# A change to a kernel

A Trainium2 kernel in raw Bass. Each change is traced through the code before it is run; then its result is given, and at the end why.

## The inputs

From the reference program:

~~~python
kernel_name = 'mk_flamingo_gated_d1_seqx_r4_957b65'
~~~

The reference program's inputs, by name, type and shape:

~~~text
x: float32 [4, 512, 512]
ctx_2048: float32 [4, 1601, 512]
g_xattn: float32 [1]
g_ffn: float32 [1]
L0_xattn_q_w: float32 [512, 512]
L0_xattn_q_b: float32 [512]
L0_xattn_k_w: float32 [512, 512]
L0_xattn_k_b: float32 [512]
L0_xattn_v_w: float32 [512, 512]
L0_xattn_v_b: float32 [512]
L0_xattn_k_img_w: float32 [512, 512]
L0_xattn_k_img_b: float32 [512]
L0_xattn_v_img_w: float32 [512, 512]
L0_xattn_v_img_b: float32 [512]
L0_xattn_o_w: float32 [512, 512]
L0_xattn_o_b: float32 [512]
L0_xattn_norm_q_w: float32 [512]
L0_xattn_norm_k_w: float32 [512]
L0_xattn_norm_k_img_w: float32 [512]
L0_ffn_w_gate: float32 [512, 8]
L0_ffn_w_gate_up: float32 [8, 512, 512]
L0_ffn_w_down: float32 [8, 256, 512]
L0_ffn_w_sh_gate_up: float32 [512, 2048]
L0_ffn_w_sh_down: float32 [1024, 512]
~~~

## The kernel

This version passes the check below. Parts that the changes do not touch are left out, as marked.

~~~python
import numpy as np
from contextlib import ExitStack
import concourse.bass as bass
from concourse import mybir
F32 = mybir.dt.float32
F32R = mybir.dt.float32r
U32 = mybir.dt.uint32
ACT = mybir.ActivationFunctionType
ALU = mybir.AluOpType
AX = mybir.AxisListType
NB = 4
D = 512
LQ = 512
NTXT, NIMG = 1344, 257
NK = NTXT + NIMG
NKP = NK + 1
NKT = 13
# ... lines 18 to 20 left out
NE = 8
NG = 4 * NB
NT = 4 * NB
CAP = NB * LQ
# ... lines 25 to 31 left out
def program(nc, ap, ctx):
    pe, dve, act, pool, sp = nc.tensor, nc.vector, nc.scalar, nc.gpsimd, nc.sync
    def sem(name):
        return ctx.enter_context(nc.semaphore(name))
    def sb(stack, name, shape, dt):
        return stack.enter_context(nc.sbuf_tensor(name, shape, dt))
    def mm3(out, ah, al, bh, bl, first, last):
        pe.matmul(out, ah, bh, start=first, stop=False)
        pe.matmul(out, ah, bl, start=False, stop=False)
        return pe.matmul(out, al, bh, start=False, stop=last)
    ps = ctx.enter_context(nc.psum_tensor("ps", [128, 8, 512], F32))
    KHd = nc.dram_tensor("KHd", (D, NCOL), F32).ap()
    KLd = nc.dram_tensor("KLd", (D, NCOL), F32).ap()
    Vd = nc.dram_tensor("Vd", (NCOL, D), F32).ap()
    QHd = nc.dram_tensor("QHd", (NB, D, LQ), F32).ap()
# ... lines 47 to 54 stand in the diff
    gin = sb(ctx, "gin", [128, 2], F32)
    st3 = sb(ctx, "st3", [128, NT, 12], F32)
    Kst = [sb(ctx, "Kst0", [128, 4, NKP], F32R)]
    Qst = [sb(ctx, "Qst0", [128, 4, LQ], F32R)]
    kflat = Kst[0][:].rearrange("p a b -> p (a b)")
    def in_kst0(at, k, n):
        return kflat[:, at:at + k * n].rearrange("p (k n) -> p k n", k=k)
# ... lines 62 to 69 stand in the diff
    s_wq, s_wt, s_wi = sem("s_wq"), [sem(f"s_wt{i}") for i in range(2)], [sem(f"s_wi{i}") for i in range(2)]
    s_bq, s_bt, s_bi = sem("s_bq"), sem("s_bt"), sem("s_bi")
    s_ob = sem("s_ob")
# ... lines 73 to 81 left out
    p_tr, a_tr, d_tr = sem("p_tr"), sem("a_tr"), sem("d_tr")
# ... lines 83 to 90 left out
    s_mrow = [sem(f"s_mrow{i}") for i in range(2)]
    s_ind1, s_wo = sem("s_ind1"), sem("s_wo")
    p_ra, d_ra = sem("p_ra"), sem("d_ra")
    d_mx, a_mh = sem("d_mx"), sem("a_mh")
    d_add = sem("d_add")
    p_sc, a_exp = sem("p_sc"), sem("a_exp")
    p_pv, p_tot = sem("p_pv"), sem("p_tot")
# ... lines 98 to 105 stand in the diff
    d_rs, a_rs = sem("d_rs"), sem("a_rs")
    s_gu = sem("s_gu")
    a_early, d_early = sem("a_early"), sem("d_early")
# ... lines 109 to 137 left out
    LAG = 3
    NIT = NU + LAG + 1
    MM, TR = [], [("x", 0)]
# ... lines 141 to 146 left out
    NMM, NTR = len(MM), len(TR)
    mm_no = {x: n for n, x in enumerate(MM)}
    tr_no = {x: n for n, x in enumerate(TR)}
# ... lines 150 to 161 left out
    CH = [(0, 448), (448, 896), (896, NTXT), (NTXT, NKP)]
    def max_order():
        blocks = [(j, qt) for j in range(4) for qt in range(4)]
        long = [(c, *x) for c in (0, 1) for x in blocks]
        short = [(c, *x) for c in (2, 3) for x in blocks]
        order = long[:14]
        for i in range(18):
            order += [short[i], long[14 + i]]
# ... lines 170 to 176 stand in the diff
    Kst.append(sb(p2, "Kst1", [128, 4, NKP], F32R))
    Vg = [sb(p2, "Vg0", [128, NKT, 128], F32)]
    ones = sb(p2, "ones", [128, 32], F32)
    P = [sb(p2, f"P{i}", [128, 4, LQ], F32) for i in range(4)]
    fill = sb(p2, "fill", [128, 88], F32)
    Qst.append(sb(p2, "Qst1", [128, 4, LQ], F32R))
    Vg.append(sb(p2, "Vg1", [128, NKT, 128], F32))
    Qst.append(sb(p2, "Qst2", [128, 4, LQ], F32R))
    sacc = sb(p2, "sacc", [128, 4, LQ], F32)
    aTh = sb(p2, "aTh", [128, 4, LQ], F32R)
    aTl = sb(p2, "aTl", [128, 4, LQ], F32R)
    Woh = sb(p2, "Woh", [128, 4, D], F32R)
# ... lines 189 to 195 stand in the diff
    sb(p2w, "front", [128, 4 * NKP + 2 * NKT * 128 + 32 + 4 * 4 * LQ + 88 + 3 * 4 * LQ], F32)
    wo = sb(p2w, "wo", [128, 4, D], F32)
    p2w.close()
# ... lines 199 to 222 left out
    qxflat = Qst[0][:].rearrange("p a b -> p (a b)")
# ... lines 224 to 230 left out
    def all_projected(engine):
        engine.wait_ge(p_mm, NMM)
        engine.wait_ge(d_mm, NMM)
        engine.wait_ge(p_tr, NTR)
        engine.wait_ge(a_tr, NTR)
        engine.wait_ge(d_tr, NTR)
# ... lines 237 to 240 left out
    def load_keys(G, part, rows=(0, 1, 2), first=0, last=1280):
        s, t0, i0 = G % 2, TEXT_AT[G // 4], IMAGE_AT[G // 4]
        pieces = [(first, last, t0 + first)] if part == 0 else [(1280, NTXT, t0 + 1280), (NTXT, NK, i0), (NK, NKP, i0 + NIMG - 1)]
        for r in rows:
            p0, d = 32 * r, (KHd, KHd, KLd)[r]
            for c0, c1, at in pieces:
                sp.dma_start(Kst[s][p0:p0 + 32, :, c0:c1].bitcast(F32), head_rows(d, G, at, at + c1 - c0),
                             allow_slow_non_contiguous=c1 - c0 == 1).then_inc(s_key[s][part], 16)
    def load_queries(G):
        for p0, d in ((0, QHd), (32, QLd), (64, QHd)):
            sp.dma_start(Qst[G % 3][p0:p0 + 32].bitcast(F32), head_rows(d[G // 4], G, 0, LQ)).then_inc(s_qry[G % 3], 16)
    def load_values(G):
# ... lines 253 to 255 left out
        sp.dma_start(Vg[s][:, 0:10, :], Vd[t0:t0 + 1280, rows].rearrange("(t p) d -> p t d", p=128)).then_inc(s_val[s], 16)
        sp.dma_start(Vg[s][0:64, 10, :], Vd[t0 + 1280:t0 + NTXT, rows]).then_inc(s_val[s], 16)
        sp.dma_start(Vg[s][64:128, 10, :], Vd[i0:i0 + 64, rows]).then_inc(s_val[s], 16)
        sp.dma_start(Vg[s][:, 11, :], Vd[i0 + 64:i0 + 192, rows]).then_inc(s_val[s], 16)
        sp.dma_start(Vg[s][0:65, 12, :], Vd[i0 + 192:i0 + NIMG, rows]).then_inc(s_val[s], 16)
    def store_mrow(G):
        sp.wait_ge(a_mh, G + 1)
        sp.dma_start(Qst[G % 3][96:98].bitcast(F32), mrh[:].bitcast(F32)).then_inc(s_mrow[G % 2], 16)
        sp.wait_ge(d_ra, rows_ra(G) + 1)
        sp.dma_start(Qst[G % 3][98:100].bitcast(F32), mrl[:].bitcast(F32)).then_inc(s_mrow[G % 2], 16)
    def sp_project():
# ... lines 267 to 274 left out
        def load_chunk(n):
            c0, c1 = chunk_cols(n)
# ... lines 277 to 279 left out
        def store_queries(k):
            s, b, c0 = k % 2, k // 4, 128 * (k % 4)
# ... lines 282 to 286 left out
        def store_keys(n):
            c0, c1 = chunk_cols(n)
# ... lines 289 to 355 left out
    def pe_transposed(src, rows, n):
        bank = tr_bank(n)
# ... lines 358 to 360 left out
        for g in range(4):
            ins = pe.transpose(ps[:, bank, 128 * g:128 * g + rows], src[:, 128 * g:128 * g + 128], ident[:rows, :rows])
        ins.then_inc(p_tr, 1)
    def pe_max_unit(G, m, r, bank):
        c, j, qt = ORDER_MAX[m]
        c0, c1 = CH[c]
        pe.matmul(ps[:, bank, 0:c1 - c0], Qst[G % 3][0:96, j, 128 * qt:128 * qt + 128], Kst[G % 2][0:96, j, c0:c1],
                  start=True, stop=True).then_inc(p_ra, 1)
    def pe_mrow(bank):
        for qt in range(4):
            ins = pe.transpose(ps[0:8, bank, 128 * qt:128 * qt + 128], mx[:, qt].rearrange("p k j -> p (k j)"), ident[:])
        ins.then_inc(p_ra, 1)
    def pe_project():
# ... lines 374 to 376 left out
        def project(item, rows, ah, al, wh, wl):
# ... lines 378 to 380 left out
            for kk in range(4):
# ... lines 382 to 384 left out
                ins = mm3(ps[:rows, 2 + m % 4, :], ah[:, kk, :], al[:, kk, :], wh[:, kk, :], wl[:, kk, :], kk == 0, kk == 3)
            ins.then_inc(p_mm, 1)
        def project_keys(u, kv):
            n, rows = u // 2, tile_rows(u)
            c0 = 128 * (u % 2)
# ... lines 390 to 396 left out
        ra = 0
        def units(i, part):
            nonlocal ra
            first, last = units_behind(i - LAG - 1), units_behind(i - LAG)
            for r in range(first, last):
                if (r - first) != part:
                    continue
                if ra == 0:
                    pe.wait_ge(s_key[0][0], 48)
                    pe.wait_ge(s_qry[0], 48)
                    pe.wait_ge(a_tr, TR4)
                    pe.wait_ge(d_tr, TR4)
                if ra == 14:
                    pe.wait_ge(s_key[0][1], 144)
                if ra >= 2:
                    pe.wait_ge(d_ra, ra - 1)
                pe_max_unit(0, ra, ra, ra % 2)
                ra += 1
# ... lines 415 to 448 left out
    def act_project():
# ... lines 450 to 456 left out
        def chunk_high(n):
            c0, c1 = chunk_cols(n)
# ... lines 459 to 485 left out
        def k_high(u):
            n, rows, c0 = u // 2, tile_rows(u), 128 * (u % 2)
# ... lines 488 to 535 left out
    def dve_max_unit(m, ra, bank):
        c, j, qt = ORDER_MAX[m]
        c0, c1 = CH[c]
        out = mp[:, 4 * qt + j, c:c + 1] if c < 3 else mx[:, qt, 1, j:j + 1]
        dve.wait_ge(p_ra, ra + 1)
        dve.reduce_max(out, ps[:, bank, 0:c1 - c0], AX.X).then_inc(d_ra, 1)
    def act_rows_high(G, bank):
        act.wait_ge(p_ra, rows_ra(G) + 1)
        if G:
            act.wait_ge(s_mrow[(G - 1) % 2], 32 * ((G - 1) // 2 + 1))
        act.activation(mrh[:], ps[0:8, bank, :], ACT.Copy).then_inc(a_mh, 1)
    def dve_rows_low(G, bank):
        dve.wait_ge(a_mh, G + 1)
        dve.tensor_sub(mrl[:], ps[0:8, bank, :], mrh[:].bitcast(F32)).then_inc(d_ra, 1)
# ... lines 550 to 553 left out
    def dve_project():
# ... lines 555 to 622 left out
        def k_low(u):
            n, rows, c0 = u // 2, tile_rows(u), 128 * (u % 2)
# ... lines 625 to 627 left out
        def units(i, part):
            first, last = units_behind(i - LAG - 1), units_behind(i - LAG)
            if first + part < last:
                dve_max_unit(first + part, first + part, (first + part) % 2)
# ... lines 632 to 688 left out
    def pool_project():
# ... lines 690 to 693 left out
        def chunk_low(n):
            c0, c1 = chunk_cols(n)
# ... lines 696 to 731 left out
    ah = [Qst[0][:, 0:2, :], Qst[0][:, 2:4, :]]
# ... lines 733 to 758 left out
    UPPER, ONES = cst[:, 0:128], cst[:, 128:256]
# ... lines 760 to 791 left out
        return (4, 2, 3, 4, 4, 5, 6, 4)[k] if k < 8 else 6
    def across_before(k):
# ... lines 794 to 804 stand in the diff
        return 14 * G + (kt + 1 if kt < 10 else kt + 2)
# ... lines 806 to 812 stand in the diff
    PROJECTED = {5: 0, 9: 1, 15: 2}
    def a_high(G):
        return aTh[:, G % 4, :] if G < 12 else Qst[1 if G < 14 else 2][:, 2 * (G % 2), :]
    def a_low(G):
        return aTl[:, G % 4, :] if G < 12 else Qst[1 if G < 14 else 2][:, 2 * (G % 2) + 1, :]
    def slot(G, kt):
        return (NKT * G + kt) % 4
# ... lines 820 to 823 left out
    def sp_attend():
# ... lines 825 to 828 left out
        for step in range(NSTEP):
            G, kt = divmod(step, NKT)
            pG = G - 1
            if kt == 12 and G + 1 < NG:
                store_mrow(G + 1)
            if kt == 1 and G >= 1 and pG + 2 < NG:
                sp.wait_ge(p_pv, pv_no(pG, 12))
                load_values(pG + 2)
            for i in range(3):
                if step == LASTG + 2 + 3 * i:
                    if i == 0:
                        sp.wait_ge(p_pv, pv_no(NG - 2, 12))
                        sp.wait_ge(p_sc, exp_no(NG - 2, 12, 3))
# ... lines 842 to 844 left out
                    for q in range(2):
                        sp.dma_start(early[:, :, 256 * q:256 * q + 256], first_weights(2 * i, q)).then_inc(s_gu, 16)
# ... lines 847 to 866 stand in the diff
            if kt == 10 and G + 2 < NG:
                sp.wait_ge(p_sc, exp_no(G, 9, 3))
                load_keys(G + 2, 0, first=640)
            if kt == 12 and G + 2 < NG:
                sp.wait_ge(p_sc, exp_no(G, 12, 3))
# ... lines 872 to 874 left out
    def pe_heads(bank, w, pt, p0, p1_, first, last):
        for j in range(4):
            ins = pe.matmul(ps[32 * j:32 * j + 32, bank, :], w(j), pt[p0:p1_, j, :], start=first, stop=last, tile_position=(p0, 32 * j))
        return ins
    def pe_project_tile(b, t, bank):
        for kk in range(4):
            ins = mm3(ps[:, bank, :], a_high(4 * b + kk)[:, 128 * t:128 * t + 128], a_low(4 * b + kk)[:, 128 * t:128 * t + 128],
                      Woh[:, kk, :], Wol[:, kk, :], kk == 0, kk == 3)
        ins.then_inc(p_ra, 1)
    def pe_across(k):
# ... lines 885 to 888 left out
        elif k in (5, 6):
            pe.wait_ge(d_last, 24)
        for g in range(4):
            ins = pe.transpose(ps[:, across_bank(k), 128 * g:128 * g + 128], xn_at(k)[:, 128 * g:128 * g + 128], ident[:])
        ins.then_inc(p_xt, 1)
# ... lines 894 to 903 stand in the diff
                s = G % 2
# ... lines 905 to 913 stand in the diff
            e = exp_no(G, kt, j)
            if kt == 0 and j == 0:
                pe.wait_ge(s_key[s][0], 48 + 96 * (G // 2))
                pe.wait_ge(s_qry[G % 3], 48 * (G // 3 + 1))
                pe.wait_ge(s_mrow[s], 32 * (G // 2 + 1))
# ... lines 919 to 926 left out
            pe.matmul(ps[:m, 2 + (e - 1) % 3, :], Kst[s][0:100, j, 128 * kt:128 * kt + m], Qst[G % 3][0:100, j, :],
                      start=True, stop=True).then_inc(p_sc, 1)
        def weigh(G, kt, p0, p1_, first, last):
            s = G % 2
# ... lines 931 to 955 stand in the diff
        def image(G):
# ... lines 957 to 963 stand in the diff
            else:
                pe.wait_ge(d_ra, ra)
# ... lines 966 to 968 left out
        for step in range(NSTEP):
            G, kt = divmod(step, NKT)
            more = G + 1 < NG
            plan = PLAN[kt] if more else [0] * 7
            at = sum(map(sum, PLAN[:kt])) if more else 0
            upto = [at + sum(plan[:i]) for i in range(8)]
            def place(i):
                units(G + 1, upto[i], plan[i])
# ... lines 977 to 979 left out
            if kt == 0:
                place(0)
                place(1)
                if G:
                    image(G - 1)
# ... lines 985 to 999 left out
            if kt == 12:
                both_halves_of_10(G)
# ... lines 1002 to 1008 stand in the diff
            if kt == 11:
                text_end(G)
# ... lines 1011 to 1014 left out
            place(6)
            if G in PROJECTED and kt in (4, 6, 8, 10):
# ... lines 1017 to 1026 stand in the diff
            pe.wait_ge(a_ath, NG + t)
            pe.wait_ge(d_last, 4 * t + 12)
            pe.wait_ge(d_ra, ra - min(t, 1))
            pe_project_tile(NB - 1, t, TAIL_BANKS[t])
            ra += 1
        pe.wait_ge(a_exp, exp_no(NG - 1, 12, 3))
# ... lines 1033 to 1044 left out
    def act_across(k):
        act.wait_ge(p_xt, k + 1)
        v = ps[:, across_bank(k), :].rearrange("p (g s) -> p g s", g=4)
        act.activation(xTh[k // 4][:, :, 128 * (k % 4):128 * (k % 4) + 128], v, ACT.Copy).then_inc(a_xt, 1)
    def act_attend():
        act.wait_ge(p_mm, NMM)
        def exps(G, kt, j):
            m = 128 if kt < 12 else 65
            if j == 0 and NKT * G + kt >= 4:
                fG, fk = divmod(NKT * G + kt - 4, NKT)
                act.wait_ge(p_pv, pv_no(fG, fk))
                if fG == NG - 1 and fk < 10:
                    act.wait_ge(d_add, 4 * fG + max(1, fk))
                elif fk < 8:
                    act.wait_ge(g_sum, sum_no(fG, fk))
                elif fk < 10:
                    act.wait_ge(d_add, 4 * fG + (2 if fk == 8 else 4))
                else:
                    act.wait_ge(p_tot, tot_no(fG, fk))
            if j == 2 and kt == 11 and G < NG - 1:
                act.wait_ge(d_add, 4 * G + 1)
            e = exp_no(G, kt, j)
            act.wait_ge(p_sc, e)
            act.activation(P[slot(G, kt)][:m, j, :], ps[:m, 2 + (e - 1) % 3, :], ACT.Exp, scale=SCALE).then_inc(a_exp, 1)
# ... lines 1069 to 1101 stand in the diff
                all_projected(act)
            if step in (3, 5, 7, 9):
                k = (step - 3) // 2
                act.wait_ge(s_wo, 16)
                act.activation(Woh[:, k], wo[:, k], ACT.Copy).then_inc(a_woh, 1)
            for i in range(3):
                if step == LASTG + 4 + 3 * i:
                    hi = guh[0][:, 2 * i:2 * i + 2] if i < 2 else dnh[0]
                    act.wait_ge(s_gu, 32 * (i + 1))
                    act.activation(hi, early, ACT.Copy).then_inc(a_early, 1)
# ... lines 1112 to 1114 left out
        def split_last(t):
            cs = slice(128 * t, 128 * t + 128)
            act.wait_ge(d_last, 4 * t + 11)
            act.activation(a_high(NG - 1)[:, cs], oi[:, cs], ACT.Copy).then_inc(a_ath, 1)
# ... lines 1119 to 1126 left out
    def dve_project_tile(b, t, ra, bank):
        k = 4 * b + t
        dve.wait_ge(p_ra, ra + 1)
        dve.scalar_tensor_tensor(acc[:, k, :], ps[:, bank, :], tg[:, 0:1], acc[:, k, :], ALU.mult, ALU.add).then_inc(d_ra, 1)
        dve.wait_ge(d_ra, ra + 1)
        dve.bn_stats(st3[:, k, 0:6], acc[:, k, :]).then_inc(d_st3, 1)
        dve.wait_ge(d_st3, 2 * k + 1)
        dve.bn_aggr(st3[:, k, 6:8], st3[:, k, 0:6]).then_inc(d_st3, 1)
    def variance(b):
        v = st3[:, 4 * b:4 * b + 4, :]
        dve.wait_ge(d_st3, 2 * (4 * b + 4))
        dve.tensor_scalar(v[:, :, 8], v[:, :, 7], 1e-5, None, ALU.add).then_inc(d_rs, 1)
    def inverse_root(b):
        v = st3[:, 4 * b:4 * b + 4, :]
        dve.wait_ge(a_rs, b + 1)
        dve.reciprocal(v[:, :, 10], v[:, :, 9]).then_inc(d_rs, 1)
    def normed(k):
        if k >= 8:
            dve.wait_ge(s_scat[(k - 8) // 4], 128)
        dve.tensor_scalar(xn_at(k), acc[:, k, :], st3[:, k, 6:7], st3[:, k, 10:11], ALU.subtract, ALU.mult).then_inc(d_xn3, 1)
    def dve_across(k):
        dve.wait_ge(a_xt, k + 1)
        v = ps[:, across_bank(k), :].rearrange("p (g s) -> p g s", g=4)
        cs = slice(128 * (k % 4), 128 * (k % 4) + 128)
        dve.tensor_sub(xTl[k // 4][:, :, cs], v, xTh[k // 4][:, :, cs].bitcast(F32)).then_inc(d_xt, 1)
    def dve_attend():
        dve.wait_ge(d_ob, NT)
        dve.memset(ones[:], 1.0).then_inc(d_ones, 1)
        ra = 65
# ... lines 1156 to 1162 stand in the diff
            dve.wait_ge(g_sum, sum_no(G, 6))
            dve.tensor_tensor(sacc[:, 3:4], sacc[:, 3:4], P[slot(G, 7)][:, 3:4], ALU.add).then_inc(d_add, 1)
        def sum_of_last(kt):
            G = NG - 1
            dve.wait_ge(a_exp, exp_no(G, kt, 3))
            if kt == 1:
                dve.wait_ge(p_tot, 5 * (G - 1) + TEXT_TOTAL)
            else:
                dve.wait_ge(d_add, 4 * G + kt - 1)
            dve.tensor_tensor(sacc[:], (P[slot(G, 0)] if kt == 1 else sacc)[:], P[slot(G, kt)][:], ALU.add).then_inc(d_add, 1)
        def add_to_sum(G, kt, h):
            dve.wait_ge(a_exp, exp_no(G, kt, 3))
            if kt == 8:
# ... lines 1176 to 1184 stand in the diff
            more = G + 1 < NG
            plan = PLAN[kt] if more else [0] * 7
            at = sum(map(sum, PLAN[:kt])) if more else 0
            upto = [at + sum(plan[:i]) for i in range(8)]
            if step == 2:
                all_projected(dve)
            if kt == 6 and 1 <= G < NG:
# ... lines 1192 to 1222 stand in the diff
                if more:
                    dve_text_maxima(G + 1, ra)
                add_to_sum(G, 8, slice(0, 4))
# ... lines 1226 to 1238 stand in the diff
                    hi, lo = (guh[0][:, 2 * i:2 * i + 2], gul[0][:, 2 * i:2 * i + 2]) if i < 2 else (dnh[0], dnl[0])
                    dve.wait_ge(a_early, i + 1)
                    dve.tensor_tensor(lo, early, hi.bitcast(F32), ALU.subtract).then_inc(d_early, 1)
            if step == NKT * NG:
# ... lines 1243 to 1254 stand in the diff
            dve.tensor_tensor(a_low(NG - 1)[:, cs], oi[:, cs], a_high(NG - 1)[:, cs].bitcast(F32), ALU.subtract).then_inc(d_last, 1)
        def project_last(t):
# ... lines 1257 to 1265 stand in the diff
            dve.tensor_tensor(ot[:, cs], ot[:, cs], rt[:, cs], ALU.mult).then_inc(d_last, 1)
# ... lines 1267 to 1273 stand in the diff
        for b in range(NB - 1):
            inverse_root(b)
        dve.wait_ge(d_rs, 6)
# ... lines 1277 to 1291 left out
    def pool_attend():
        all_projected(pool)
        def first_sum(G):
            if G:
                pool.wait_ge(p_tot, 5 * (G - 1) + TEXT_TOTAL)
            for j in (0, 2):
                pool.wait_ge(a_exp, exp_no(G, 1, j + 1))
                h = slice(j, j + 2)
                pool.tensor_tensor(sacc[:, h], P[slot(G, 0)][:, h], P[slot(G, 1)][:, h], ALU.add).then_inc(g_sum, 1)
        def add(G, kt):
            pool.wait_ge(a_exp, exp_no(G, kt, 3))
            pool.wait_ge(g_sum, sum_no(G, kt) - 1)
# ... lines 1304 to 1328 stand in the diff
                add(G, kt - 1)
            if step == 12:
                pool.wait_ge(a_woh, 4)
                pool.wait_ge(d_add, 4)
                for k in range(4):
# ... lines 1334 to 1341 stand in the diff
    dve_attend()
    pool_attend()
    NTILE = 2 * NBLK
# ... lines 1345 to 1354 left out
    def gu_landed(q):
        return 16 * sum(1 if 4 <= p < TAIL else 2 for p in range(1, q + 1) if raw_slot(p) == raw_slot(q))
# ... lines 1357 to 1375 left out
    def sp_ffn():
        sp.wait_ge(p_tot, 5 * (NG - 1) + IMAGE_TOTAL)
        sp.wait_ge(p_pv, pv_no(NG - 1, 12))
# ... lines 1379 to 1443 left out
        for k in range(NT):
            sp.wait_ge(d_ga, 2 * k + 2)
            if k >= 8:
                sp.wait_ge(d_acc, 4 * (14 + k // 4 - 2) + k % 4 + 1)
            sp.dma_start(ap["out"].rearrange("b (t p) d -> p (b t) d", p=128)[:, k, :], acc[:, k, :]).then_inc(s_out, 16)
        sp.wait_ge(s_out, 16 * NT)
    def pe_ffn():
        LAST_RA = 65 * NG + 8 + 4
        def gate_or_up(z, f, half):
            tb, q = tb_of(z), set_of(z)
            w, c0, i = q % 2, 256 * half + 128 * f, 2 * f + half
            if z % 2 == 0 and i == 0:
                pe.wait_ge(a_early, 3) if q == 0 else pe.wait_ge(a_gu, q)
                pe.wait_ge(d_early, 3) if q == 0 else pe.wait_ge(g_gu, q)
            if z == 0 and i < 2:
                pe.wait_ge(d_ra, LAST_RA + 3 + i)
# ... lines 1460 to 1468 left out
            elif z:
                pe.wait_ge(d_af if half else a_sg, 2 * (z - 1) + f + 1)
            for kk in range(4):
                ins = mm3(ps[:, i, :], guh[w][:, kk, c0:c0 + 128], gul[w][:, kk, c0:c0 + 128],
                          xTh[tb][:, kk, :], xTl[tb][:, kk, :], kk == 0, kk == 3)
            ins.then_inc(p_up, 1)
        def down(z):
# ... lines 1476 to 1482 left out
            for t in range(4):
# ... lines 1484 to 1486 left out
                elif use >= 2:
                    pe.wait_ge(d_acc, use - 1)
                for kk in range(2):
                    ins = mm3(ps[:, 4 + use % 2, :], ah[s][:, kk, 128 * t:128 * t + 128], al[s][:, kk, 128 * t:128 * t + 128],
                              dnh[w][:, kk, :], dnl[w][:, kk, :], kk == 0, kk == 1)
                ins.then_inc(p_dn, 1)
        def route(tb):
# ... lines 1494 to 1500 left out
            for kk in range(4):
                ins = mm3(ps[0:NE, 7, :], gth[:, kk, :], gtl[:, kk, :], xTh[tb][:, kk, :], xTl[tb][:, kk, :], kk == 0, kk == 3)
            ins.then_inc(p_rt, 1)
        def logits_across(tb):
            pe.wait_ge(d_lr, tb + 1)
            for t in range(4):
                ins = pe.transpose(ps[:, 7, NE * t:NE * t + NE], lrow[:, 128 * t:128 * t + 128], ident[0:NE, 0:NE])
            ins.then_inc(p_lg, 1)
        def prefix(tb):
# ... lines 1510 to 1512 left out
            ins = pe.matmul(ps[:, 7, 64:96], ONES, run[:, 4 * tb:4 * tb + 4, :].rearrange("p k e -> p (k e)"), start=False, stop=True)
            if tb == 3:
                ins = pe.matmul(ps[:, 7, 128:136], ONES, run[:, NT, :], start=True, stop=True)
            ins.then_inc(p_pf, 1)
        def rows_across(j):
# ... lines 1518 to 1525 left out
            for g in range(4):
                ins = pe.transpose(ps[:, j % 2, 128 * g:128 * g + 128], xg[i % 2][:, j % 2, 128 * g:128 * g + 128], ident[:])
            ins.then_inc(p_x, 1)
        def rows_gate_up(j):
# ... lines 1530 to 1539 left out
            for kk in range(4):
                ins = mm3(ps[:, 2 + j % 2, :], xh[:, j % 2, kk, :], xl[:, j % 2, kk, :], guh[q % 2][:, kk, :], gul[q % 2][:, kk, :], kk == 0, kk == 3)
            ins.then_inc(p_g, 1)
        def product_across(j):
# ... lines 1544 to 1547 left out
            for g in range(2):
                ins = pe.transpose(ps[:, 6 + j % 2, 128 * g:128 * g + 128], fr[:, j % 2, 128 * g:128 * g + 128], ident[:])
            ins.then_inc(p_a, 1)
        def rows_down(j):
# ... lines 1552 to 1561 left out
            for kk in range(2):
                ins = mm3(ps[:, 4 + j % 2, :], th[:, j % 2, kk, :], tl[:, j % 2, kk, :], dnh[q % 2][:, kk, :], dnl[q % 2][:, kk, :], kk == 0, kk == 1)
            ins.then_inc(p_y, 1)
        for z in range(8):
            for f in range(2):
                for half in range(2):
# ... lines 1568 to 1571 left out
                    if z in ROUTE_STEP:
# ... lines 1573 to 1575 left out
                        elif i == 1:
                            logits_across(tb)
                        elif i == 3:
# ... lines 1579 to 1592 left out
        for z in range(8, 16):
            for f in range(2):
                for half in range(2):
                    gate_or_up(z, f, half)
                    if z == 8:
                        if f == 0 and half == 0:
                            product_across(NTILE - 1)
                        elif f == 0:
                            rows_down(NTILE - 2)
                        elif half:
                            rows_down(NTILE - 1)
            if z > 8:
                down(z - 1)
# ... lines 1606 to 1612 stand in the diff
                act.wait_ge(*gu_used(q - 2))
            act.activation(guh[q % 2], gur[raw_slot(q)][:], ACT.Copy).then_inc(a_gu, 1)
        def dn_high(q):
# ... lines 1616 to 1618 left out
            act.activation(dnh[q % 2], dnr[raw_slot(q)][:], ACT.Copy).then_inc(a_dn, 1)
        def products(z, f):
# ... lines 1621 to 1628 left out
            act.activation(ah[s][:, f, :], af[:, f, :], ACT.Copy).then_inc(a_ah, 1)
        def rows_high(j):
# ... lines 1631 to 1633 left out
            act.activation(xh[:, j % 2], ps[:, j % 2, :].rearrange("p (g s) -> p g s", g=4), ACT.Copy).then_inc(a_xh, 1)
# ... lines 1635 to 1639 left out
        def product_high(j):
# ... lines 1641 to 1643 left out
            act.activation(th[:, j % 2], ps[:, 6 + j % 2, 0:256].rearrange("p (g s) -> p g s", g=2), ACT.Copy).then_inc(a_th, 1)
        act.wait_ge(s_c3, 32)
        act.activation(gth[:], gtr[:], ACT.Copy).then_inc(a_gt, 1)
        for z in range(8):
# ... lines 1648 to 1654 left out
            elif z < 7:
# ... lines 1656 to 1672 left out
        for z in range(8, 16):
# ... lines 1674 to 1678 left out
            if q + 1 < NSET:
                if z % 2 == 0:
                    gu_high(q + 1)
                else:
# ... lines 1683 to 1689 stand in the diff
            dve.wait_ge(a_sg, 2 * z + f + 1)
            if z:
                dve.wait_ge(d_al, 2 * z + f - 1)
            dve.tensor_tensor(af[:, f, :], sg[:, f, :], ps[:, 2 * f + 1, :], ALU.mult).then_inc(d_af, 1)
            dve.wait_ge(a_ah, 2 * z + f + 1)
            dve.tensor_sub(al[s][:, f, :], af[:, f, :], ah[s][:, f, :].bitcast(F32)).then_inc(d_al, 1)
        def down(z):
            for t in range(4):
# ... lines 1698 to 1706 left out
                dve.scalar_tensor_tensor(acc[:, k, :], ps[:, 4 + use % 2, :], tg[:, 1:2], acc[:, k, :], ALU.mult, ALU.add).then_inc(d_acc, 1)
# ... lines 1708 to 1712 left out
        def wide(v, shape):
            return v.broadcast_to(shape)
        def choose(tb):
# ... lines 1716 to 1729 left out
            dve.tensor_tensor(hot[:], wide(IOTA.unsqueeze(1).unsqueeze(1), [128, 4, 2, NE]),
                              wide(ixf[:, k0:k0 + 4, :].unsqueeze(3), [128, 4, 2, NE]), ALU.is_equal).then_inc(d_hot, 1)
            dve.wait_ge(d_hot, 2 * tb + 1)
            dve.tensor_tensor(both[:], hot[:, :, 0, :], hot[:, :, 1, :], ALU.add).then_inc(d_hot, 1)
            dve.wait_ge(d_hot, 2 * tb + 2)
            for t in range(4):
                k = k0 + t
                dve.wait_ge(d_run, k + 1)
                dve.tensor_tensor(run[:, k + 1, :], run[:, k, :], both[:, t, :], ALU.add).then_inc(d_run, 1)
        def place(tb):
            k0 = 4 * tb
            dve.wait_ge(p_pf, tb + 1)
            dve.tensor_tensor(rank[:], ps[:, 7, 64:96].rearrange("p (k e) -> p k e", k=4),
                              wide(EBASE.unsqueeze(1), [128, 4, NE]), ALU.add).then_inc(d_pos, 1)
            dve.wait_ge(d_pos, 4 * tb + 1)
            dve.tensor_tensor(hot[:], hot[:], wide(rank[:].unsqueeze(2), [128, 4, 2, NE]), ALU.mult).then_inc(d_pos, 1)
            dve.wait_ge(d_pos, 4 * tb + 2)
            dve.tensor_reduce(posf[:, k0:k0 + 4, :], hot[:], axis=AX.X, op=ALU.add).then_inc(d_pos, 1)
            dve.wait_ge(d_pos, 4 * tb + 3)
            dve.tensor_copy(pos[:, k0:k0 + 4, :], posf[:, k0:k0 + 4, :]).then_inc(d_pos, 1)
        def table():
            count, blocks, first = tab[:, 0, 0:NE], tab[:, 1, 0:NE], tab[:, 2, 0:NE]
# ... lines 1752 to 1756 left out
            dve.tensor_tensor(w8, wide(count.unsqueeze(2), [128, NE, NE]), wide(STEPS.unsqueeze(1), [128, NE, NE]), ALU.is_gt).then_inc(d_tab, 1)
# ... lines 1758 to 1942 left out
def kernel(**inputs):
    import concourse.bacc as _bacc
    from concourse.bass_utils import run_bass_kernel_spmd as _run
    def X(n):
# ... lines 1947 to 1972 left out
    ins, ap = {}, {}
# ... lines 1974 to 1981 left out
~~~

## The check

Each version is built for the chip and then run in the instruction-level simulator with its race detector on. The run must end, and the outputs must be finite and agree with the reference within bounds. A version can fail by a data race, a semaphore race, a deadlock, NaN or inf, wrong values, a read of memory that it has not written, or a refusal by the build. The simulator fills memory that was never written with NaN and refuses most reads of bytes that still belong to an earlier tile.

## Change 1, to the kernel above

~~~diff
--- before.py
+++ after.py
@@ -47,8 +47,8 @@
     QLd = nc.dram_tensor("QLd", (NB, D, LQ), F32).ap()
     Xg = nc.dram_tensor("Xg", (NE * CAP, D), F32).ap()
     Yg = nc.dram_tensor("Yg", (256 * NBLK, D), F32).ap()
-    Td = nc.dram_tensor("Td", (4, LQ), F32).ap()
-    Rd = nc.dram_tensor("Rd", (4, LQ), F32).ap()
+    Td = nc.dram_tensor("Td", (4, 2, LQ), F32).ap()
+    Rd = nc.dram_tensor("Rd", (4, 2, LQ), F32).ap()
     ident = sb(ctx, "ident", [128, 128], F32)
     acc = sb(ctx, "acc", [128, NT, D], F32)
     tg = sb(ctx, "tg", [128, 2], F32)
@@ -62,8 +62,8 @@
     p12 = ExitStack()
     mp = sb(p12, "mp", [128, 16, 3], F32)
     mx = sb(p12, "mx", [128, 4, 2, 4], F32)
-    mrh = sb(p12, "mrh", [8, LQ], F32R)
-    mrl = sb(p12, "mrl", [8, LQ], F32R)
+    ms = sb(p12, "ms", [128, 2, LQ], F32)
+    mrh, mrl = ms[0:8, 0, :].bitcast(F32R), ms[0:8, 1, :].bitcast(F32R)
     s_const = sem("s_const")
     a_tg = sem("a_tg")
     s_x = [sem(f"s_x{i}") for i in range(4)]
@@ -98,8 +98,8 @@
     g_sum = sem("g_sum")
     d_ones = sem("d_ones")
     a_woh, g_wol = sem("a_woh"), sem("g_wol")
-    a_txt, d_oi, d_img, g_oi, d_inv = sem("a_txt"), sem("d_oi"), sem("d_img"), sem("g_oi"), sem("d_inv")
-    a_ath, g_atl = sem("a_ath"), sem("g_atl")
+    a_txt, a_img, g_oi, d_inv = sem("a_txt"), sem("a_img"), sem("g_oi"), sem("d_inv")
+    a_ath, d_atl = sem("a_ath"), sem("d_atl")
     d_st3 = sem("d_st3")
     d_last = sem("d_last")
     s_den = sem("s_den")
@@ -170,7 +170,7 @@
         return order + short[18:]
     ORDER_MAX = max_order()
     def rows_ra(G):
-        return 64 + 65 * G + 4 * sum(x < G for x in (5, 9))
+        return 64 + 36 * G + 4 * sum(x < G for x in (5, 9))
     def head_rows(d, G, c0, c1):
         return d[128 * (G % 4):128 * (G % 4) + 128, c0:c1].rearrange("(j p) s -> p j s", p=32)
     p2 = ExitStack()
@@ -189,7 +189,7 @@
     Wol = sb(p2, "Wol", [128, 4, D], F32R)
     rt2 = sb(p2, "rt", [128, 2, D], F32)
     ot2 = sb(p2, "ot", [128, 2, D], F32)
-    rc = sb(p2, "rc", [128, 16], F32)
+    rc = sb(p2, "rc", [128, 32], F32)
     oi = sb(p2, "oi", [128, D], F32)
     p2.close()
     p2w = ExitStack()
@@ -794,11 +794,25 @@
         return (None, None, None, 0, 3, None, None, 4)[k] if k < 8 else (6 if k == 8 else k - 1)
     def xn_at(k):
         return (xnA, xnB)[k // 4 % 2][:, k % 4, :]
-    BANKS_RA = (0, 1, 5)
+    PV, TOTALS = 5, 7
     NSTEP = NKT * NG + 2
     LASTG = NKT * (NG - 1)
-    UNITS = (7, 6, 3, 6, 5, 6, 6, 6, 6, 5, 6, 2, 0)
-    PLAN = [[1] * n + [0] * (7 - n) for n in UNITS]
+    PLAN = [(1, 1, 1, 0, 1, 0, 0), (1, 1, 1, 1, 0, 0, 0), (1, 0, 0, 1, 0, 0, 0)]
+    PLAN += [(1, 1, 1, 0, 0, 0, 0)] * 8 + [(1, 0, 0, 0, 0, 0, 0), (0,) * 7]
+    NEV = 35
+    def max_events():
+        b = [(j, qt) for j in range(4) for qt in range(4)]
+        wide = [((0, *x), (1, *x)) for x in b[:14]]
+        lone = [((c, *x),) for c in (0, 1, 2) for x in b[14:]]
+        third = [((2, *b[i]), (2, *b[i + 1])) for i in range(0, 14, 2)]
+        image = [((3, j, qt), (3, j + 1, qt)) for j in (0, 2) for qt in range(4)]
+        first = [x for w, o in zip(wide[:6], lone) for x in (w, o)]
+        return first + wide[6:] + third + image
+    EVENTS = max_events()
+    def ring(n):
+        return (0, 1) if n % 2 else (6, 7)
+    FIRST_OF_PART_1 = min(i for i, x in enumerate(EVENTS) if x[0][0] > 1)
+    FIRST_IN_TOTALS = 13
     def exp_no(G, kt, j):
         return 52 * G + 4 * kt + j + 1
     def pv_no(G, kt):
@@ -806,7 +820,7 @@
     def tot_no(G, kt):
         return 5 * G + {10: 3, 11: 4, 12: 5}[kt]
     TEXT_TOTAL, IMAGE_TOTAL = 2, 5
-    LAST_IMAGE = 5
+    LAST_IMAGE = 6
     TAIL_BANKS = (0, 1, 0, 1)
     def sum_no(G, kt):
         return 8 * G + max(1, kt) + 1
@@ -847,20 +861,22 @@
             if kt == 2 and G < NG:
                 sp.dma_start(Xg[1024 * G:1024 * G + 1024, :], ap["zeros"]).then_inc(s_zero, 16)
             if 1 <= G < NG:
-                rt = rt2[:, pG % 2, :]
                 if kt == 3:
-                    sp.wait_ge(d_img, 2 * pG + 1)
-                    sp.dma_start(Td, rt[0:128:32, :]).then_inc(s_den, 16)
+                    sp.wait_ge(a_txt, 2 * pG + 2)
+                    sp.wait_ge(a_img, 2 * pG + 2)
+                    sp.dma_start(Td, ms[0:128:32, :, :]).then_inc(s_den, 16)
                 if kt == 4:
                     sp.wait_ge(s_den, 112 * pG + 16)
-                    sp.dma_start(rc[:], Td.rearrange("h (b c) -> (h b) c", c=16)).then_inc(s_den, 16)
+                    sp.dma_start(rc[:], Td.rearrange("h t (b c) -> (h t b) c", c=32)).then_inc(s_den, 16)
                 if kt == 6:
                     sp.wait_ge(d_inv, G)
-                    sp.dma_start(Rd.rearrange("h (b c) -> (h b) c", c=16), rc[:]).then_inc(s_den, 16)
+                    sp.dma_start(Rd.rearrange("h t (b c) -> (h t b) c", c=32), rc[:]).then_inc(s_den, 16)
                 if kt == 7:
                     sp.wait_ge(s_den, 112 * pG + 48)
+                    if pG:
+                        sp.wait_ge(g_oi, 3 * pG)
                     for j in range(4):
-                        sp.dma_start(rt[32 * j:32 * j + 32, :], Rd[j].partition_broadcast(32)).then_inc(s_den, 16)
+                        sp.dma_start(rt2[32 * j:32 * j + 32, :, :], Rd[j].partition_broadcast(32)).then_inc(s_den, 16)
             if kt == 5 and G + 2 < NG:
                 sp.wait_ge(p_sc, exp_no(G, 4, 3))
                 load_keys(G + 2, 0, last=640)
@@ -894,10 +910,14 @@
     def pe_attend():
         pe.wait_ge(d_mm, NMM)
         ra = 65
-        def ra_bank():
-            if ra >= 68:
-                pe.wait_ge(d_ra, ra - 2)
-            return BANKS_RA[(ra - 65) % 3]
+        def ring_free(n):
+            if n == 65:
+                pe.wait_ge(d_ra, 65)
+            elif n == 66:
+                pe.wait_ge(a_tr, NTR)
+                pe.wait_ge(d_tr, NTR)
+            else:
+                pe.wait_ge(d_ra, n - 1)
         def units(G, m, n):
             nonlocal ra
             for i in range(m, m + n):
@@ -905,9 +925,16 @@
                 if i == 0:
                     pe.wait_ge(s_key[s][0], 48 + 96 * (G // 2))
                     pe.wait_ge(s_qry[G % 3], 48 * (G // 3 + 1))
-                if i == 14:
+                if i == FIRST_OF_PART_1:
                     pe.wait_ge(s_key[s][1], 144 * (G // 2 + 1))
-                pe_max_unit(G, i, ra, ra_bank())
+                if i == FIRST_IN_TOTALS and G >= 2:
+                    pe.wait_ge(a_img, 2 * (G - 1))
+                ring_free(ra)
+                for (c, j, qt), bank in zip(EVENTS[i], ring(ra)):
+                    c0, c1 = CH[c]
+                    ins = pe.matmul(ps[:, bank, 0:c1 - c0], Qst[G % 3][0:96, j, 128 * qt:128 * qt + 128],
+                                    Kst[s][0:96, j, c0:c1], start=True, stop=True)
+                ins.then_inc(p_ra, 1)
                 ra += 1
         def score(G, kt, j):
             s, m = G % 2, 128 if kt < 12 else 65
@@ -931,25 +958,24 @@
             if kt == 0:
                 pe.wait_ge(s_val[s], 80 * (G // 2 + 1))
                 if G:
-                    pe.wait_ge(d_oi, G)
-                else:
-                    pe.wait_ge(a_tr, NTR)
-                    pe.wait_ge(d_tr, NTR)
+                    pe.wait_ge(a_img, 2 * G - 1)
             pe.wait_ge(a_exp, exp_no(G, kt, 3))
-            pe_heads(6, lambda j: Vg[s][p0:p1_, kt, 32 * j:32 * j + 32], P[slot(G, kt)], p0, p1_, first, last).then_inc(p_pv, 1)
+            pe_heads(PV, lambda j: Vg[s][p0:p1_, kt, 32 * j:32 * j + 32], P[slot(G, kt)], p0, p1_, first, last).then_inc(p_pv, 1)
         def total(G, kt, p0, p1_, first, last):
-            pe_heads(7 if G < NG - 1 else LAST_IMAGE, lambda j: ones[p0:p1_, :], P[slot(G, kt)], p0, p1_, first, last).then_inc(p_tot, 1)
+            pe_heads(TOTALS if G < NG - 1 else LAST_IMAGE, lambda j: ones[p0:p1_, :], P[slot(G, kt)], p0, p1_, first, last).then_inc(p_tot, 1)
         def text_end(G):
             weigh(G, 9, 0, 128, False, False)
             weigh(G, 10, 0, 64, False, True)
         def both_halves_of_10(G):
             pt = P[slot(G, 10)]
             pe.wait_ge(a_txt, 2 * G + 1)
-            pe.wait_ge(d_img, 2 * G) if G else pe.wait_ge(d_ones, 1)
+            pe.wait_ge(a_img, 2 * G) if G else pe.wait_ge(d_ones, 1)
+            if G + 1 < NG:
+                pe.wait_ge(d_ra, ra)
             for j in range(4):
-                tot = pe.matmul(ps[32 * j:32 * j + 32, 7, :], ones[0:64, :], pt[0:64, j, :],
+                tot = pe.matmul(ps[32 * j:32 * j + 32, TOTALS, :], ones[0:64, :], pt[0:64, j, :],
                                 start=True, stop=False, tile_position=(0, 32 * j))
-                pv = pe.matmul(ps[32 * j:32 * j + 32, 6, :], Vg[G % 2][64:128, 10, 32 * j:32 * j + 32], pt[64:128, j, :],
+                pv = pe.matmul(ps[32 * j:32 * j + 32, PV, :], Vg[G % 2][64:128, 10, 32 * j:32 * j + 32], pt[64:128, j, :],
                                start=True, stop=False, tile_position=(64, 32 * j))
             tot.then_inc(p_tot, 1)
             pv.then_inc(p_pv, 1)
@@ -957,7 +983,7 @@
             weigh(G, 11, 0, 128, False, False)
             weigh(G, 12, 0, 65, False, True)
             pe.wait_ge(d_add, 4 * G + (4 if G < NG - 1 else 9))
-            pe_heads(7, lambda j: ones[:, :], sacc, 0, 128, False, True).then_inc(p_tot, 1)
+            pe_heads(TOTALS, lambda j: ones[:, :], sacc, 0, 128, False, True).then_inc(p_tot, 1)
         def image_total(G):
             if G < NG - 1:
                 pe.wait_ge(a_txt, 2 * G + 2)
@@ -1002,7 +1028,7 @@
                 if more:
                     pe.wait_ge(d_mx, G + 2)
                     pe.wait_ge(d_ra, ra)
-                    pe_mrow(BANKS_RA[(ra - 65) % 3])
+                    pe_mrow(ring(ra)[0])
                     ra += 1
             place(2)
             scored(2)
@@ -1017,10 +1043,11 @@
                 b = PROJECTED[G]
                 if kt == 4:
                     pe.wait_ge(a_ath, 4 * b + 4)
-                    pe.wait_ge(g_atl, 4 * b + 4)
+                    pe.wait_ge(d_atl, 4 * b + 4)
                     if b == 0:
                         pe.wait_ge(g_wol, 4)
-                pe_project_tile(b, (kt - 4) // 2, ra_bank())
+                ring_free(ra)
+                pe_project_tile(b, (kt - 4) // 2, ring(ra)[0])
                 ra += 1
         def project_last(t):
             nonlocal ra
@@ -1069,33 +1096,48 @@
         def txt_weighed(G):
             act.wait_ge(p_pv, pv_no(G, 9) + 1)
             if G >= 2:
-                act.wait_ge(g_oi, 2 * (G - 1))
-            act.activation(ot2[:, G % 2, :], ps[:, 6, :], ACT.Copy).then_inc(a_txt, 1)
+                act.wait_ge(d_atl, G - 1)
+            act.activation(ot2[:, G % 2, :], ps[:, PV, :], ACT.Copy).then_inc(a_txt, 1)
         def txt_total(G):
             act.wait_ge(p_tot, 5 * G + TEXT_TOTAL)
-            act.activation(rt2[:, G % 2, :], ps[:, 7, :], ACT.Copy).then_inc(a_txt, 1)
+            act.wait_ge(s_mrow[(G + 1) % 2], 32 * ((G + 1) // 2 + 1))
+            act.activation(ms[:, 0, :], ps[:, TOTALS, :], ACT.Copy).then_inc(a_txt, 1)
+        def img_weighed(G):
+            act.wait_ge(p_pv, pv_no(G, 12))
+            if G:
+                act.wait_ge(g_oi, 3 * G)
+            act.activation(oi[:], ps[:, PV, :], ACT.Copy).then_inc(a_img, 1)
+        def img_total(G):
+            act.wait_ge(p_tot, 5 * G + IMAGE_TOTAL)
+            act.activation(ms[:, 1, :], ps[:, TOTALS, :], ACT.Copy).then_inc(a_img, 1)
         def split(G):
             if G == 0:
                 act.wait_ge(g_wol, 4)
-            act.wait_ge(g_oi, 2 * G + 2)
+            act.wait_ge(g_oi, 3 * G + 3)
             if G in (4, 8):
                 act.wait_ge(p_ra, rows_ra(G + 2) + 1)
             if G >= 12:
                 act.wait_ge(p_sc, exp_no(13 if G < 14 else 14, 12, 3))
-            act.activation(a_high(G), oi[:], ACT.Copy).then_inc(a_ath, 1)
+            act.activation(a_high(G), ot2[:, G % 2, :], ACT.Copy).then_inc(a_ath, 1)
         for step in range(NSTEP):
             G, kt = divmod(step, NKT)
-            if kt == 1 and 2 <= G < NG:
-                split(G - 2)
             if kt == 0 and 0 < G < NG:
                 txt_total(G - 1)
+            if kt == 2 and 0 < G < NG:
+                img_total(G - 1)
             for j in range(4):
                 if G < NG:
                     exps(G, kt, j)
+                    if kt == 1 and j == 1 and G >= 1:
+                        img_weighed(G - 1)
+                        if G >= 2:
+                            split(G - 2)
                     if kt == 11 and j == 2:
                         txt_weighed(G)
                     if kt == 12 and j == 1 and G + 1 < NG:
-                        act_rows_high(G + 1, BANKS_RA[(rows_ra(G + 1) - 65) % 3])
+                        if G:
+                            act.wait_ge(s_den, 112 * (G - 1) + 16)
+                        act_rows_high(G + 1, ring(rows_ra(G + 1))[0])
             if step == NKT * NG - 1:
                 split(NG - 2)
             if step == 2:
@@ -1156,7 +1198,16 @@
         def units(G, m, n):
             nonlocal ra
             for i in range(m, m + n):
-                dve_max_unit(i, ra, BANKS_RA[(ra - 65) % 3])
+                (c, j, qt), k = EVENTS[i][0], len(EVENTS[i])
+                bank, cols = ring(ra)[0], CH[c][1] - CH[c][0]
+                if c == 3:
+                    out = mx[:, qt, 1, j:j + k]
+                elif c == 2:
+                    out = mp[:, 4 * qt + j:4 * qt + j + 4 * k - 3:4, 2]
+                else:
+                    out = mp[:, 4 * qt + j, c:c + k]
+                dve.wait_ge(p_ra, ra + 1)
+                dve.reduce_max(out, ps[:, bank:bank + k, 0:cols] if k > 1 else ps[:, bank, 0:cols], AX.X).then_inc(d_ra, 1)
                 ra += 1
         def add_head_of_7(G):
             dve.wait_ge(a_exp, exp_no(G, 7, 3))
@@ -1176,9 +1227,13 @@
                 dve.wait_ge(g_sum, sum_no(G, 7))
             dve.wait_ge(d_add, 4 * G + (1 if kt == 8 else 2))
             dve.tensor_tensor(sacc[:, h], sacc[:, h], P[slot(G, kt)][:, h], ALU.add).then_inc(d_add, 1)
-        def text_scaled():
-            ot = ot2[:, pG % 2, :]
-            dve.tensor_tensor(ot, ot, ps[:, 7, :], ALU.mult).then_inc(d_img, 1)
+        def split(G):
+            dve.wait_ge(a_ath, G + 1)
+            if G in (4, 8):
+                dve.wait_ge(p_ra, rows_ra(G + 2) + 1)
+            if G >= 12:
+                dve.wait_ge(p_sc, exp_no(13 if G < 14 else 14, 12, 3))
+            dve.tensor_tensor(a_low(G), ot2[:, G % 2, :], a_high(G).bitcast(F32), ALU.subtract).then_inc(d_atl, 1)
         for step in range(NSTEP):
             G, kt = divmod(step, NKT)
             pG = G - 1
@@ -1192,31 +1247,15 @@
                 dve.wait_ge(s_den, 112 * pG + 32)
                 dve.reciprocal(rc[:], rc[:]).then_inc(d_inv, 1)
             if G == NG - 1 and kt > 2:
-                if kt == 9:
-                    text_scaled()
                 if kt < 11:
                     sum_of_last(kt - 1)
-            elif kt == 1 and 1 <= G < NG:
-                units(G + 1, at, upto[2] - at)
-                dve.wait_ge(p_pv, pv_no(pG, 12))
-                dve.wait_ge(a_txt, 2 * pG + 2)
-                if pG:
-                    dve.wait_ge(g_atl, pG)
-                    dve.wait_ge(a_ath, pG)
-                dve.tensor_tensor(oi[:], ps[:, 6, :], rt2[:, pG % 2, :], ALU.mult).then_inc(d_oi, 1)
-                units(G + 1, upto[2], sum(plan[2:]))
-            elif kt == 2 and 1 <= G < NG:
-                units(G + 1, at, upto[4] - at)
-                dve.wait_ge(p_tot, 5 * pG + IMAGE_TOTAL)
-                dve.wait_ge(d_oi, G)
-                dve.tensor_tensor(rt2[:, pG % 2, :], rt2[:, pG % 2, :], ps[:, 7, :], ALU.mult).then_inc(d_img, 1)
-                units(G + 1, upto[4], sum(plan[4:]))
+                if kt == 12:
+                    split(G - 1)
+            elif kt == 2 and 2 <= G < NG:
+                units(G + 1, at, sum(plan))
+                split(G - 2)
                 if G == NG - 1:
                     sum_of_last(1)
-            elif kt == 9 and G:
-                units(G + 1, at, upto[2] - at)
-                text_scaled()
-                units(G + 1, upto[2], sum(plan[2:]))
             elif kt == 11:
                 units(G + 1, at, sum(plan))
                 add_head_of_7(G)
@@ -1226,13 +1265,13 @@
             elif kt == 12:
                 add_to_sum(G, 9, slice(0, 2))
                 if more:
-                    dve_rows_low(G + 1, BANKS_RA[(ra - 65) % 3])
+                    dve_rows_low(G + 1, ring(ra)[0])
                     ra += 1
                 add_to_sum(G, 9, slice(2, 4))
             else:
                 units(G + 1, at, sum(plan))
             if G in PROJECTED and kt in (4, 6, 8, 10):
-                dve_project_tile(PROJECTED[G], (kt - 4) // 2, ra, BANKS_RA[(ra - 65) % 3])
+                dve_project_tile(PROJECTED[G], (kt - 4) // 2, ra, ring(ra)[0])
                 ra += 1
             for i in range(3):
                 if step == LASTG + 4 + 3 * i:
@@ -1243,12 +1282,12 @@
                 for b in range(NB - 1):
                     variance(b)
         G = NG - 1
-        rt, ot = rt2[:, G % 2, :], ot2[:, G % 2, :]
+        rt, ot = rt2[:, 1, :], ot2[:, G % 2, :]
         def results_of_last(t):
             cs = slice(128 * t, 128 * t + 128)
             dve.reciprocal(rt[:, cs], ps[:, LAST_IMAGE, cs]).then_inc(d_last, 1)
             dve.wait_ge(d_last, 4 * t + 9)
-            dve.tensor_tensor(oi[:, cs], ps[:, 6, cs], rt[:, cs], ALU.mult).then_inc(d_last, 1)
+            dve.tensor_tensor(oi[:, cs], ps[:, PV, cs], rt[:, cs], ALU.mult).then_inc(d_last, 1)
             dve.wait_ge(d_last, 4 * t + 10)
             dve.tensor_tensor(oi[:, cs], oi[:, cs], ot[:, cs], ALU.add).then_inc(d_last, 1)
             dve.wait_ge(a_ath, NG + t)
@@ -1257,9 +1296,10 @@
             dve_project_tile(NB - 1, t, ra + t, TAIL_BANKS[t])
         dve.wait_ge(a_txt, 2 * G + 1)
         dve.wait_ge(p_tot, 5 * G + TEXT_TOTAL)
+        dve.wait_ge(g_oi, 3 * G)
         for t in range(4):
             cs = slice(128 * t, 128 * t + 128)
-            dve.reciprocal(rt[:, cs], ps[:, 7, cs]).then_inc(d_last, 1)
+            dve.reciprocal(rt[:, cs], ps[:, TOTALS, cs]).then_inc(d_last, 1)
         dve.wait_ge(d_last, 4)
         for t in range(4):
             cs = slice(128 * t, 128 * t + 128)
@@ -1267,7 +1307,7 @@
         dve.wait_ge(d_last, 8)
         dve.wait_ge(p_pv, pv_no(G, 12))
         dve.wait_ge(p_tot, 5 * G + IMAGE_TOTAL)
-        dve.wait_ge(g_atl, G)
+        dve.wait_ge(d_atl, G)
         dve.wait_ge(a_ath, G)
         results_of_last(0)
         results_of_last(1)
@@ -1304,25 +1344,17 @@
             h = slice(0, 3 if kt == 7 else 4)
             pool.tensor_tensor(sacc[:, h], sacc[:, h], P[slot(G, kt)][:, h], ALU.add).then_inc(g_sum, 1)
         def normalise(G):
-            ot, rt = ot2[:, G % 2, :], rt2[:, G % 2, :]
+            ot = ot2[:, G % 2, :]
             pool.wait_ge(d_add, 4 * G + 8)
-            pool.wait_ge(d_oi, G + 1)
-            pool.wait_ge(d_img, 2 * G + 2)
-            pool.tensor_tensor(oi[:], oi[:], ot, ALU.add).then_inc(g_oi, 1)
-            pool.wait_ge(g_oi, 2 * G + 1)
+            pool.wait_ge(a_txt, 2 * G + 1)
+            pool.wait_ge(a_img, 2 * G + 1)
             pool.wait_ge(s_den, 112 * (G + 1))
-            pool.tensor_tensor(oi[:], oi[:], rt, ALU.mult).then_inc(g_oi, 1)
-        def split(G):
-            pool.wait_ge(a_ath, G + 1)
-            if G in (4, 8):
-                pool.wait_ge(p_ra, rows_ra(G + 2) + 1)
-            if G >= 12:
-                pool.wait_ge(p_sc, exp_no(13 if G < 14 else 14, 12, 3))
-            pool.tensor_tensor(a_low(G), oi[:], a_high(G).bitcast(F32), ALU.subtract).then_inc(g_atl, 1)
+            pool.tensor_tensor(oi[:], oi[:], rt2[:, 1, :], ALU.mult).then_inc(g_oi, 1)
+            pool.tensor_tensor(ot, ot, rt2[:, 0, :], ALU.mult).then_inc(g_oi, 1)
+            pool.wait_ge(g_oi, 3 * G + 2)
+            pool.tensor_tensor(ot, ot, oi[:], ALU.add).then_inc(g_oi, 1)
         for step in range(NSTEP):
             G, kt = divmod(step, NKT)
-            if kt == 1 and 2 <= G < NG:
-                split(G - 2)
             if G < NG - 1 and kt == 2:
                 first_sum(G)
             if G < NG - 1 and 3 <= kt < 9:
@@ -1334,8 +1366,6 @@
                     pool.tensor_tensor(Wol[:, k], wo[:, k], Woh[:, k].bitcast(F32), ALU.subtract).then_inc(g_wol, 1)
             if kt == 12 and 1 <= G < NG:
                 normalise(G - 1)
-                if G == NG - 1:
-                    split(G - 1)
     sp_attend()
     pe_attend()
     act_attend()
@@ -1606,7 +1636,7 @@
         down(15)
     def act_ffn():
         act.wait_ge(d_rs, 8)
-        act.wait_ge(g_atl, 15)
+        act.wait_ge(d_atl, 15)
         def gu_high(q):
             act.wait_ge(s_gur[raw_slot(q)], gu_landed(q))
             if q >= 2:
@@ -1683,7 +1713,7 @@
                     dn_high(q + 1)
     def dve_ffn():
         dve.wait_ge(d_rs, 8)
-        dve.wait_ge(g_atl, 15)
+        dve.wait_ge(d_atl, 15)
         def products(z, f):
             s = z % 2
             dve.wait_ge(p_up, 4 * z + 2 * f + 2)
~~~

### Trace

1. The hunks in order, without judgement.
- `Td`, `Rd` become (4, 2, LQ).
- `mrh`, `mrl` become views of a new `ms` [128, 2, 512] F32.
- `d_oi`, `d_img`, `g_atl` go; `a_img`, `d_atl` come.
- `rows_ra` becomes 64 + 36G + 4 per earlier projection.
- `rc` is 32 wide.
- `PV` = bank 5, `TOTALS` = bank 7, `LAST_IMAGE` = 6. Units become `EVENTS` on the bank pairs (0,1) and (6,7), with a new `PLAN`.
- sp: one denominator trip for text and image, and a new wait on `g_oi`.
- pe: `ring_free`, paired maxima, new waits around banks 5 and 7.
- act: `img_weighed`, `img_total`, new waits, `split` from `ot2`.
- dve: two-bank `reduce_max`, `split`, removal of `text_scaled` and the `oi` product.
- pool: a new `normalise`, no `split`.
- Tail and FFN: `d_atl` in place of `g_atl`.

2. `ms`, `rc` and shapes. The old `mrh` and `mrl` are 2048 bytes each per partition; `ms` is 4096, so there is no growth. `rc` grows by 64 bytes; the total cannot be formed. `Td` grouped as (h t b) gives 4·2·16 = 128 rows of 32, matching `rc`. `ms[0:128:32]` gives 4 partitions of [2, 512], matching `Td`. These close.

3. Can ACT overwrite `mrh` while its DMA still reads it? `txt_total(g)` waits `s_mrow[(g+1)%2]` at 32·((g+1)//2+1), the full count of both stores for g+1. For g=0 that is `s_mrow[1]` at 32, for g=14 `s_mrow[1]` at 256. `img_total` follows on the same queue and needs the same fact. In the other direction, `act_rows_high(G+1)` waits `s_den` at 112(G-1)+16, which is the `Td` read completed; `dve_rows_low` follows through `a_mh`. Closed.

4. `s_den` increments: 16 (`Td`), 16 (`rc`), 16 (`Rd`), 4·16, so 112 per group. Can the next `Td` be counted with unfinished broadcasts? The next `Td` waits `a_img` 2pG+2, which follows `img_weighed` waiting `g_oi` 3·pG, which follows `normalise` waiting for the full 112·pG. Closed. The broadcast into `rt2` waits `g_oi` 3·pG, so the earlier readers of `rt2` are finished.

5. Events: 14 wide + 6 lone + 7 third + 8 image = 35 = `NEV`. `PLAN` sums to 4+4+2+8·3+1 = 35. Each of the groups 1 to 15 thus adds 35 maxima and 1 mrow, 36, which agrees with `rows_ra`. Output slices: a third pair such as (j=0, qt=0),(0,1) writes `mp` rows 0 and 4, `0:5:4`; the pair b[12], b[13] has j=3, qt 0 and 1, rows 3 and 7. An image pair writes `mx[:, qt, 1, j:j+2]`. A wide event writes columns 0 and 1. All closed.

6. Does the ring trample bank 7? A group starts at ra 65+36G+4x, which is odd, so even-numbered events take (0,1). Odd events 1 to 11 are lone and take bank 6 alone. Event 12 takes (0,1) and event 13 is the first on (6,7). `pe.wait_ge(a_img, 2 * (G - 1))` at 13 puts it behind ACT's read of the image totals. Tiles of `PROJECTED` shift the parity only from kt 4 on, where 13 events are already placed. Before `TOTALS` is rewritten, `both_halves_of_10` waits `d_ra` at ra. Reuse of a pair: `ring_free(n)` waits `d_ra` n-1, so entry n-2 is read. Closed by these waits.

7. `oi` and `ot2`. `img_weighed(G)` waits `g_oi` 3G before writing `oi`. `txt_weighed(G)` waits `d_atl` G-1, so `split(G-2)` has read that half of `ot2`. DVE's split waits `a_ath`, which follows `g_oi` 3G+3. Pool waits `g_oi` 3G+2 between its products and its add. At the tail, `rt2[:, 1]` is written after `g_oi` 45, all of `normalise(0..14)`. Closed.

8. Tail banks. `PV` = 5 and `LAST_IMAGE` = 6 swap roles with the old 6 and 5. The transposes k = 5, 6 wait `d_last` 24, which is all 8 + 4·4 tail operations. The header of the bank table is left out; the printed wait covers both banks either way if the values 5 and 6 in the table are banks.

9. The count of `d_ra` has changed, so every fixed use of it needs a check. In the passing code: 65 for group 0, 65·15 for the others, 12 project tiles, 4 last tiles: 1040+12+4 = 1056. In the changed code: 65 + 15·36 = 605, plus 12 = 617, plus 4 = 621. Inside attention the uses go through `ra` or `rows_ra`, which follow, but for the fixed 65 in `ring_free`, which group 0 still gives. Does anything outside keep the old number?

10. In `pe_ffn`: `LAST_RA = 65 * NG + 8 + 4`. With `NG = 4 * NB` = 16 that is 1052. Then `if z == 0 and i < 2: pe.wait_ge(d_ra, LAST_RA + 3 + i)`, thus 1055 for i=0 and 1056 for i=1. In the passing code 1055 and 1056 are exactly tail tiles 2 and 3, the last users of banks 0 and 1 in `TAIL_BANKS = (0, 1, 0, 1)`. No hunk touches this line: the hunks near it are the tail of `dve_attend`, pool, and then `act_ffn` and `dve_ffn`.

11. Can `d_ra` still reach 1055? Its printed incrementers are `dve_max_unit`, the new `reduce_max`, `dve_rows_low` and `scalar_tensor_tensor` in `dve_project_tile`. The last one ends it at 621. The old total 1056 equals `LAST_RA` + 4, so no hidden increment lay before this wait in the passing code, and the hunks add none. 434 increments are missing.

12. Effect: PE stops at the first `gate_or_up(0, 0, 0)` with `d_ra` at 621 against 1055. PE's later `p_up` increments never come, DVE's `products` waits on `p_up`, and the `d_acc` that `sp_ffn` needs for the outputs never moves. PE is in program order, so nothing after the wait can release it. This is met on every schedule.

13. Weighing. The new accesses of `ms`, banks 5 to 7, `oi`, `ot2` and `rt2` that steps 3 to 8 trace all close at printed waits, so no race or wrong value is found earlier. The one certain fault is the stale `LAST_RA`: a wait for 1055 on a semaphore that ends at 621. The forecast is a hang at the start of the FFN; the residual doubt lies in the left-out lines and in a race that they could hide earlier.

Verdict before the run: it deadlocks (chance of passing: 3 in 100).

### Result

The version deadlocked.

~~~text
DeadlockException: Deadlock detected!
simulate(): machine quiescent with 22 timeline(s) still parked — deadlock:
  core 0 I-15157: parked on SemWait { wait: SyncWait { sync_type: semaphore, id: 228, ant_name: Some("a_gu"), wait_mode: sem_ge_imm, wait_value: Some(1), wait_reg: None }, receive_overhead_ns: 0 }
  core 0 I-16416: parked on SemWait { wait: SyncWait { sync_type: semaphore, id: 165, ant_name: Some("d_ra"), wait_mode: sem_ge_imm, wait_value: Some(1055), wait_reg: None }, receive_overhead_ns: 12 }
  core 0 I-19660: parked on SemWait { wait: SyncWait { sync_type: semaphore, id: 192, ant_name: Some("p_xt"), wait_mode: sem_ge_imm, wait_value: Some(5), wait_reg: None }, receive_overhead_ns: 8 }
  core 0 I-20463: parked on SemWait { wait: SyncWait { sync_type: semaphore, id: 206, ant_name: Some("p_rt"), wait_mode: sem_ge_imm, wait_value: Some(1), wait_reg: None }, receive_overhead_ns: 7 }
[cut]
~~~

## Trying a fix

Steps 10 to 12 found it: I-16416 waits for `d_ra` at 1055, from the stale `LAST_RA`, while the changed count ends at 621. `LAST_RA` must be 617, everything before the four last tiles, so the waits become 620 and 621. The message is cut; no other stale count is printed.

~~~diff
--- before.py
+++ after.py
@@ -1479,5 +1479,5 @@
         sp.wait_ge(s_out, 16 * NT)
     def pe_ffn():
-        LAST_RA = 65 * NG + 8 + 4
+        LAST_RA = rows_ra(NG - 1) + 1 + 4
         def gate_or_up(z, f, half):
             tb, q = tb_of(z), set_of(z)
~~~

`rows_ra(15)` is 64 + 540 + 8 = 612; the last row transpose and the four tiles of the third projection bring 617. Waits for 620 and 621 then name tail tiles 2 and 3, the last readers of banks 0 and 1. No memory is added. The risk is the FFN, which the hang kept from running: left-out waits there may have relied on Pool's old split or hold another old count. That is possible but less likely than a pass. Chance of passing: 77 in 100.

The patched version passed the check.

The run confirms the forecast: with `LAST_RA` at 617 the kernel ends and agrees with the reference, and the left-out FFN waits held in the simulator; the patched version was not run on a chip. The patch cures the fault. It gives up no overlap and no part of the change, and it adds no wait. Because it calls `rows_ra`, a later change to that helper also moves the FFN waits.

## Why change 1 failed

The rule, which follows from the code and the message, is that a greater-or-equal wait on a semaphore whose increments each add 1, as those of `d_ra` do, needs that many increments. Before the change `d_ra` ended at 1056 and so met both waits: it reached 1055 and 1056 exactly at the last uses of banks 0 and 1, which the FFN takes over. A chip would hang too (not run): the Trainium skill's debugging page lists unsatisfiable semaphore waits as a cause of hangs.

The trace in hindsight. Steps 9 to 12 decided it: the recount of `d_ra` to 621 against the untouched wait for 1055, 434 short.

Step 8 rested partly on the left-out header of the bank table, and step 11 covered unseen lines by matching the old total 1056 to `LAST_RA` + 4.

The doubt over an earlier race, left in step 13, is settled for the simulator by the pass of the patched version, which keeps the new banks and buffers; no second fault appeared.

To carry over. When a change alters how many increments a shared counter receives, recompute every absolute wait on that counter, including constants in later phases that the diff does not touch.
